# A change to a kernel

A Trainium2 kernel in raw Bass. Each change is traced through the code before it is run; then its result is given, and at the end why.

## The inputs

From the reference program:

~~~python
kernel_name = 'mk_gnn_ffn_d2_gnn_r16_4bb171'
~~~

The reference program's inputs, by name, type and shape:

~~~text
x: float32 [6250, 256]
src: int32 [100000]
dst: int32 [100000]
edge_attr_4: float32 [100000, 4]
edge_weight: float32 [100000]
L0_gnn_W1: float32 [256, 512]
L0_gnn_b1: float32 [512]
L0_gnn_W2: float32 [512, 256]
L0_gnn_b2: float32 [256]
L0_ffn_router_w: float32 [8, 256]
L0_ffn_w1: float32 [8, 256, 256]
L0_ffn_b1: float32 [8, 256]
L0_ffn_w2: float32 [8, 256, 256]
L0_ffn_b2: float32 [8, 256]
L1_gnn_mlp_w: float32 [5, 512, 256]
L1_gnn_mlp_b: float32 [5, 256]
L1_gnn_ew1: float32 [5, 1, 128]
L1_gnn_ew2: float32 [5, 3, 128]
L1_gnn_bn_g: float32 [5, 256]
L1_gnn_bn_b: float32 [5, 256]
L1_ffn_W_gat: float32 [256, 16]
L1_ffn_att_src: float32 [4, 4]
L1_ffn_att_dst: float32 [4, 4]
L1_ffn_b_gat: float32 [16]
L1_ffn_ln_gamma: float32 [16]
L1_ffn_ln_beta: float32 [16]
L1_ffn_W1: float32 [4, 256, 512]
L1_ffn_b1: float32 [4, 512]
L1_ffn_W2: float32 [4, 512, 256]
L1_ffn_b2: float32 [4, 256]
L1_ffn_edge_index: int32 [2, 65536]
~~~

## The kernel

This version passes the check below. Parts that the changes do not touch are left out, as marked.

~~~python
from contextlib import ExitStack
import concourse.bass as bass
from concourse import mybir
F32 = mybir.dt.float32
I32 = mybir.dt.int32
BF16 = mybir.dt.bfloat16
F16 = mybir.dt.float16
F32R = mybir.dt.float32r
ALU = mybir.AluOpType
ACT = mybir.ActivationFunctionType
AX = mybir.AxisListType
ds = bass.ds
P = 128
N, D = 6250, 256
NT = -(-N // P)
NP = NT * P
FB = D // P
# ... lines 18 to 24 left out
GT = 7
NG = NT // GT
GW = GT * P
# ... lines 28 to 34 left out
HEADS, XD = 4, 4
# ... lines 36 to 40 left out
START = 1
# ... lines 42 to 79 left out
    return sum(pairs_in(n) for n in range(l))
def chunks_before(l):
    return sum(chunks_in(n) for n in range(l))
class Chain:
    def __init__(self, eng, sem, base=0):
        self.eng, self.sem, self.n = eng, sem, base
    def __call__(self, ins, wait=True):
        self.n = self.n + 1
        ins.then_inc(self.sem, 1)
        if wait:
            self.eng.wait_ge(self.sem, START + self.n)
def hold(eng):
    eng.nop(nofuse=True)
class Shared:
    pass
class Space:
# ... lines 96 to 101 left out
    def sem(self, name, dma=False, pool_dma=False):
        handle = self.nc.alloc_semaphore(f"{self.name}_{name}")
        if not pool_dma:
            self.sems.append(handle)
        if not (dma or pool_dma):
            self.nc.sync.sem_inc(handle, START)
        return handle
class Sort:
    def __init__(self, sp, sh, T, nchunks, key, rec, row, cw, one, cuts=(), keys=NT, win=None,
# ... lines 111 to 125 left out
        self.after = sp.sb("after", [lanes, nchunks])
# ... lines 127 to 133 left out
        self.link, self.summed, self.turned = sp.sem("link"), sp.sem("summed"), sp.sem("turned")
# ... lines 135 to 143 left out
    def dve_keys(self, nc, dve):
# ... lines 145 to 152 left out
        if self.by_act and self.win is None:
            nc.vector.sem_inc(self.keyed, 1)
        link(nc.vector.memset(self.pos, 0.0))
        link(nc.vector.memset(self.ends[:, 0:1], 0.0))
        if self.win is not None:
            self._mark(nc, dve, link)
            link(nc.vector.tensor_copy(self.by16, self.by))
            if self.by_act:
                nc.vector.sem_inc(self.keyed, 1)
# ... lines 162 to 170 left out
    def dve_places(self, nc, dve):
        sh, parts, before, keys = self.sh, self.parts, self.begun_at, self.by_dve
# ... lines 173 to 187 left out
        nc.vector.sem_inc(self.counted, 1)
        dve.wait_ge(self.summed, START + 1)
# ... lines 190 to 193 left out
        nc.vector.sem_inc(self.ends_done, 1)
# ... lines 195 to 216 left out
    def _place(self, nc, dve, link, t0, t1, more):
        sh, parts, n_t, before = self.sh, self.parts, t1 - t0, link.n
# ... lines 219 to 221 left out
        def placed(w, n):
            done = before + w * per
            for j in range(n):
                dve.wait_ge(self.link, START + done - n + 1 + j)
                nc.vector.tensor_scalar(mask[j], win, sh.wincol[0:parts, ds(w + j, 1)], None,
                                        ALU.is_equal).then_inc(self.link, 1)
            for j in range(n):
                dve.wait_ge(self.link, START + done + 1 + j)
# ... lines 230 to 233 left out
            for j in range(n):
                dve.wait_ge(self.link, START + done + (2 * n + j if j else n + 1))
                hold(dve)
                nc.vector.copy_predicated(pos, mask[j].bitcast(I32), rank[j]).then_inc(self.link, 1)
            for j in range(n if more else 0):
                dve.wait_ge(self.link, START + done + n + j + 1)
# ... lines 240 to 255 left out
        nc.vector.sem_inc(self.part_done, 1)
        return link
    def pe(self, nc, pe):
# ... lines 259 to 261 left out
        nc.tensor.matmul(self.all, sh.ones[0:parts, :], self.count, start=True, stop=True).then_inc(self.summed, 1)
# ... lines 263 to 273 left out
class PackedSort(Sort):
# ... lines 275 to 294 left out
        self.total, self.before = sp.sb("total", [P, 1]), self.sums[:, self.spare + 8:self.spare + 9]
# ... lines 296 to 301 left out
    def _mark(self, nc, dve, link):
# ... lines 303 to 328 left out
        nc.vector.sem_inc(self.totalled, 1)
# ... lines 330 to 340 left out
    def _tables(self, nc, dve, link):
# ... lines 342 to 362 left out
        nc.vector.sem_inc(self.marked, 1)
# ... lines 364 to 372 left out
        nc.vector.sem_inc(self.after_done, 1)
# ... lines 374 to 387 left out
        nc.vector.sem_inc(self.rows_done, 1)
# ... lines 389 to 391 left out
        nc.vector.sem_inc(self.rows_done, 1)
# ... lines 393 to 407 left out
        nc.tensor.matmul(self.before, self.sh.below, self.total, start=True, stop=True).then_inc(self.ranked, 1)
# ... lines 409 to 429 left out
class Scatter:
    def __init__(self, sp, T, row, rec, table, last_lanes=P):
        self.T, self.row, self.rec, self.table, self.last_lanes = T, row, rec, table, last_lanes
# ... lines 433 to 445 left out
    def pool_done(self, pool):
        for h, written in enumerate(self.written):
            pool.wait_ge(written, sum(t // EVERY % RINGS == h for t in range(self.T)) * 16)
# ... lines 449 to 459 left out
    def __init__(self, sp, nchunks, nodes, table, width, place=True):
        self.table, self.width = table, width
# ... lines 462 to 476 left out
class Aggregate:
    def __init__(self, sp, sh, g, edges, cw, agg, agge=None, place=True, by=None):
# ... lines 479 to 512 left out
    def _sums(self, nc, dve, it, i, s, edge_terms):
        for u, w in enumerate(windows_of(nc, mybir.EngineType.DVE, self.cw, i * SU + s * U, U)):
            dve.wait_ge(self.g.used, START + it * SU + (s * U + u + 1 + AHEAD))
            dve.wait_ge(self.added[(u - 1) % U], START + it * S + s + (u > 0))
            to = self.agg[:, :, ds(w * P, P)]
            prod = self.bank[u][:, 0:D].rearrange("p (f n) -> p f n", f=FB)
            nc.vector.tensor_tensor(to, to, prod, ALU.add).then_inc(self.added[u], 1)
# ... lines 520 to 544 left out
class PairAggregate(Aggregate):
# ... lines 546 to 625 left out
    def sp(self, nc, sp, l, edge_terms):
        turns, turn0 = chunks_in(l) // SU, chunks_before(l) // SU
        def relay(i, s):
# ... lines 629 to 633 left out
            nc.sync.sem_inc(self.landed, 1)
        def give(i, s, done):
            sp.wait_ge(self.attr_made, done + START)
# ... lines 637 to 655 left out
class Blocks:
    RING, LEAD = 3, 32
    APART = -(-GCODES // 512) * 512
    def __init__(self, sp, sh, rows, take, table):
        tables = rows[PAIR_ROW:PAIR_ROW + 1, :].bitcast(I32)
        self.sh, self.table = sh, table
# ... lines 662 to 671 left out
        self.stored = [sp.sem(f"stored{j}", dma=True) for j in range(2)]
# ... lines 673 to 707 left out
    def act(self, nc, act):
        act.wait_ge(self.zeroed, START + 1)
        act.wait_ge(self.ready, START + 1)
        for w in range(HK):
            if w % 4 == 0 and w + 1 < HK:
                ends = numbers_of(nc, mybir.EngineType.Activation, self.end, w, min(4, HK - w), HP)
            if w > 1:
                act.wait_ge(self.stored[w % 2], w // 2 * 16)
# ... lines 716 to 724 left out
    def sp(self, nc, sp):
        for w in range(HK):
# ... lines 727 to 729 left out
            sp.dma_start(self.table[w % NT, :, at:at + GCODES], self.kept[w % 2]).then_inc(self.stored[w % 2], 16)
        for j in range(2):
            sp.wait_ge(self.stored[j], len(range(j, HK, 2)) * 16)
class Dense:
# ... lines 734 to 747 left out
    def __init__(self, sp, sh, rows, table, blocks, banks, at_of):
        tables = rows[PAIR_ROW:PAIR_ROW + 1, :].bitcast(I32)
        self.sh, self.table, self.blocks, self.bank = sh, table, blocks, banks
# ... lines 751 to 771 left out
    def load_table(self, nc, act, l, k0, n):
        windows = numbers_of(nc, mybir.EngineType.Activation, self.at, k0, n, NT - 1)
        for k, w in enumerate(windows):
            act.dma_start(self.halves[:, k0 + k, 1, :].bitcast(F32),
                          self.table[ds(w * P, P), 0:D]).then_inc(self.fresh_here, 16)
# ... lines 777 to 828 left out
    def dve(self, nc, dve, l, i, s, settled):
# ... lines 830 to 842 left out
        for g in groups:
            n, at = self.width(g) * P, g * self.SPAN * P
            dve.wait_ge(self.spent, START + d * self.CHUNKS + (g + 1) * HW_N)
            for f in range(FB):
                u = d * self.UNITS + g * FB + f
                bank = self.bank[(g * FB + f) % len(self.bank)][:, 0:n]
                nc.vector.tensor_tensor(bank, bank, self.sh.dinv_row[:, at:at + n], ALU.mult).then_inc(self.scaled, 1)
                dve.wait_ge(self.scaled, START + u + 1)
                to = self.sh.agg[:, f, at:at + n]
                nc.vector.tensor_tensor(to, to, bank, ALU.add).then_inc(self.joined, 1)
                dve.wait_ge(self.joined, START + u + 1)
def group_rows(table, g):
    return table[ds(g * GW, GW), :].rearrange("(t p) d -> p t d", p=P)
class Grow:
    HB1, HB2, PRES, SLOTS1, SLOTS2, HIDS = 4, 2, 3, 3, 4, 4
    LEAD, COST1, COST2 = 64, 5.0, 1.76
    def __init__(self, sp, sh, spare, room, x0, both, x2, first, router, mixture):
        self.sh, self.tok, self.x0, self.both, self.x2 = sh, sh.agg, x0, both, x2
        self.first, self.router, self.mixture = first, router, mixture
        self.w1, self.w2 = sp.sb("w1", [P, XB, FB, self.HB2 * P]), sp.sb("w2", [P, XB * self.HB2, D])
        self.b1, self.b2 = sp.sb("b1", [P, XB * self.HB2]), sp.sb("b2", [P, XB, D])
# ... lines 864 to 866 left out
        hid = [sp.sb(f"hid{j}", [P, self.HB1, GW]) for j in range(2)]
# ... lines 868 to 874 left out
        self.logits, self.share = spare(P, NT, XB), spare(P, NT, XB)
# ... lines 876 to 886 left out
        self.base_here = [sp.sem(f"base_here{j}", dma=True) for j in range(3)]
# ... lines 888 to 898 left out
        self.gate = Shares(sp, self.logits, XB, True, self.share,
                           wide + [spare(P, NT, XB), spare(P, NT), spare(P, NT)])
    def sp(self, nc, sp):
# ... lines 902 to 907 left out
        for g in range(2):
            sp.dma_start(self.acc1[g], group_rows(self.x0, g)).then_inc(self.x_here[g], 16)
# ... lines 910 to 920 left out
        for g in range(NG):
            sp.wait_ge(self.both_done, START + g + 1)
            sp.dma_start(group_rows(self.both, g), self.acc1[g % 2]).then_inc(self.both_stored[g % 2], 16)
            if g + 2 < NG:
                sp.wait_ge(self.both_stored[g % 2], (g // 2 + 1) * 16)
                sp.dma_start(self.acc1[g % 2], group_rows(self.x0, g + 2)).then_inc(self.x_here[g % 2], 16)
        for j in (1, 0):
            sp.wait_ge(self.both_stored[j], len(range(j, NG, 2)) * 16)
        def load(g):
            sp.dma_start(self.acc2[g % 3], group_rows(self.both, g)).then_inc(self.base_here[g % 3], 16)
# ... lines 931 to 934 left out
        for g in range(NG):
            sp.wait_ge(self.added2, START + (g + 1) * XB * GT)
            sp.dma_start(group_rows(self.x2, g), self.acc2[g % 3]).then_inc(self.x2_stored[g % 3], 16)
# ... lines 938 to 943 left out
    def pe(self, nc, pe):
        sh = self.sh
        def up1(g, b):
            for m in range(2):
                k, at = (g * self.HB1 + b) * 2 + m, g * GW + m * HW
# ... lines 949 to 1011 left out
        def up2(n):
# ... lines 1013 to 1015 left out
            for b in range(self.HB2):
                for m in range(2):
                    k, at = (n * self.HB2 + b) * 2 + m, g * GW + m * HW
# ... lines 1019 to 1046 left out
    def reached(self, pool, t):
        first = NT * self.COST1
        work = max(0, t - self.LEAD) / E1T * (first + NG * XB * GT * self.COST2)
        done, n = (self.y1, int(work / self.COST1)) if work < first else (self.y2, int((work - first) / self.COST2))
        if n:
            pool.wait_ge(done, START + n)
    STATS, ROOT, NORMED, TURN = 0, 2, 3, 4
    def act(self, nc, act):
# ... lines 1055 to 1066 left out
        def keep(n):
# ... lines 1068 to 1140 left out
    def dve(self, nc, dve):
# ... lines 1142 to 1181 left out
        for g in range(NG):
            acc, before = self.acc2[g % 3], self.acc2[(g - 1) % 3]
            dve.wait_ge(self.base_here[g % 3], (g // 3 + 1) * 16)
            for e in range(XB):
                for s in range(GT):
                    n, a = (g * XB + e) * GT + s, acc[:, s, :]
                    share = self.share[:, g * GT + s, e:e + 1]
# ... lines 1189 to 1195 left out
                for s in range(GT):
                    n, a = (g * XB + e) * GT + s, acc[:, s, :]
                    share = self.share[:, g * GT + s, e:e + 1]
                    dve.wait_ge(self.based2, START + n + 1)
                    dve.wait_ge(self.y2, START + n + 1)
                    nc.vector.scalar_tensor_tensor(a, self.y[n % self.SLOTS2], share, a, ALU.mult,
# ... lines 1202 to 1207 left out
class Norm:
    def __init__(self, sp, sh, src, normed=None, both=None, tok=None, head=None, head_out=None, add=None,
                 summed=None, depth=2):
        self.sh, self.src, self.normed, self.both, self.tok = sh, src, normed, both, tok
        self.head, self.head_out, self.add, self.summed = head, head_out, add, summed
        self.depth = depth
        self.x, self.xn = [sp.sb(f"x{j}", [P, GT, D]) for j in range(depth)], sp.sb("xn", [P, GT, D])
        self.sum = sp.sb("sum", [P, GT, D]) if both is not None else None
# ... lines 1216 to 1219 left out
        self.link, self.stored = sp.sem("link"), sp.sem("stored")
        self.var_done, self.root_done = sp.sem("var_done"), sp.sem("root_done")
        self.turned, self.xn_done, self.out_done = sp.sem("turned"), sp.sem("xn_done"), sp.sem("out_done")
        self.stores = (normed is not None) + (both is not None) + (summed is not None)
# ... lines 1224 to 1231 left out
        if add is not None:
            self.raw = sp.sb("raw", [P, FB, GW])
# ... lines 1234 to 1236 left out
    def groups(self, eng, group):
# ... lines 1238 to 1241 left out
    def sp(self, nc, sp):
        def load(g, j):
            sp.dma_start(self.x[j % self.depth], group_rows(self.src, g)).then_inc(self.here[j % self.depth], 16)
        def load_next(g, j):
            done = g + (2 - self.depth)
            sp.wait_ge(self.stored, START + done * (16 * self.stores))
            hold(sp)
            sp.wait_ge(self.out_done, START + done)
            hold(sp)
            load(g + 1, j + 1)
        def store(g, j):
            if self.summed is not None:
# ... lines 1254 to 1257 left out
                sp.dma_start(group_rows(self.summed, g), self.x[j % self.depth]).then_inc(self.stored, 16)
            sp.wait_ge(self.out_done, START + g + 1)
            hold(sp)
            if self.normed is not None:
                sp.dma_start(group_rows(self.normed, g), self.xn).then_inc(self.stored, 16)
            if self.both is not None:
                sp.dma_start(group_rows(self.both, g), self.sum).then_inc(self.stored, 16)
# ... lines 1265 to 1272 left out
        sp.wait_ge(self.stored, START + NG * 16 * self.stores)
    PER = 3
    def dve(self, nc, dve):
        def group(g, j, i, last):
# ... lines 1277 to 1296 left out
            if self.normed is not None or self.both is not None:
                dve.wait_ge(self.stored, START + g * (16 * self.stores))
# ... lines 1299 to 1305 left out
            if self.both is not None:
                nc.vector.tensor_tensor(self.sum, x, self.xn, ALU.add).then_inc(self.out_done, 1)
            else:
                nc.vector.sem_inc(self.out_done, 1)
# ... lines 1310 to 1348 left out
    def act(self, nc, act):
        for g in range(0, NG):
            if self.add is not None:
                act.wait_ge(self.add_turned, START + g * GT)
                for f in range(FB):
                    ins = nc.scalar.activation(self.raw[:, f, :], self.add[:, f, ds(g * GW, GW)], ACT.Identity,
# ... lines 1355 to 1366 left out
class LastNorm:
    BUFS = 3
    def __init__(self, sp, sh, src, head, h16, known, summed, table, take):
        self.sh, self.src, self.head, self.h16, self.summed, self.table = sh, src, head, h16, summed, table
        self.att, self.row, self.prod, self.node, self.low = known
        self.x = [take(P, GT, D) for _ in range(self.BUFS)]
        two = lambda name, shape: [sp.sb(f"{name}{j}", shape) for j in range(2)]
        self.xn, self.raw = [take(P, GT, D) for _ in range(2)], [take(P, FB, GW) for _ in range(2)]
# ... lines 1375 to 1378 left out
        self.here = [sp.sem(f"here{j}", dma=True) for j in range(self.BUFS)]
        self.rows_stored = sp.sem("rows_stored", dma=True)
        self.stored = [sp.sem(f"stored{j}", dma=True) for j in range(self.BUFS)]
# ... lines 1382 to 1386 left out
    def sp(self, nc, sp, head, att, weights):
        def load(g):
            j = g % self.BUFS
            if g >= self.BUFS:
                sp.wait_ge(self.stored[j], g // self.BUFS * 16)
                sp.wait_ge(self.xn_done, START + (g - self.BUFS + 1) * GT)
                hold(sp)
            sp.dma_start(self.x[j], group_rows(self.src, g)).then_inc(self.here[j], 16)
        def store_rows(g):
            sp.wait_ge(self.row_ready, START + g + 1)
            hold(sp)
            sp.dma_start(group_rows(self.table, g), self.row[:, g * GT:(g + 1) * GT, :]).then_inc(self.rows_stored, 16)
        load(0)
        sp.dma_start(self.head, head.rearrange("(f p) m -> p f m", p=P)).then_inc(self.head_here, 16)
        load(1)
        for n, of in enumerate(att):
            sp.dma_start(self.att[:, n, :], of.partition_broadcast(P)).then_inc(self.att_here, 16)
        load(2)
        for g in range(NG):
            sp.wait_ge(self.added, START + (g + 1) * GT)
            hold(sp)
            sp.dma_start(group_rows(self.summed, g), self.x[g % self.BUFS]).then_inc(self.stored[g % self.BUFS], 16)
            if g and g + 2 < NG:
                load(g + 2)
            if g > 1:
                store_rows(g - 2)
            weights(sp, g)
        store_rows(NG - 2)
        store_rows(NG - 1)
        for j in range(self.BUFS):
            sp.wait_ge(self.stored[j], len(range(j, NG, self.BUFS)) * 16)
        sp.wait_ge(self.rows_stored, NG * 16)
    def act(self, nc, act):
        def apply(g):
            if g > 1:
                act.wait_ge(self.add_turned, START + (g - 1) * GT)
            for f in range(FB):
                ins = nc.scalar.activation(self.raw[g % 2][:, f, :], self.sh.h[:, f, g * GW:(g + 1) * GW], ACT.Identity,
# ... lines 1425 to 1479 left out
    def dve(self, nc, dve):
        link = Chain(dve, self.link)
        def add(g):
            x = self.x[g % self.BUFS]
            dve.wait_ge(self.here[g % self.BUFS], (g // self.BUFS + 1) * 16)
# ... lines 1485 to 1488 left out
        def spread(g):
            j, x = g % 2, self.x[g % self.BUFS]
# ... lines 1491 to 1502 left out
        def normalise(g):
            j, x = g % 2, self.x[g % self.BUFS]
# ... lines 1505 to 1512 left out
        def rows(g):
# ... lines 1514 to 1519 left out
            nc.vector.sem_inc(self.head_used, 1)
            for n, to in ((0, row[:, :, 0:HEADS]), (1, self.node[:, here, 0:HEADS])):
                link(nc.vector.tensor_tensor(prod, h16, across(n), ALU.mult))
                link(nc.vector.tensor_reduce(to, by_head(prod), AX.X, ALU.add))
# ... lines 1524 to 1542 left out
class Degree:
    COLS = 16
    STEPS = -(-E1T // COLS)
    def __init__(self, sp, sh, win, rec, out):
# ... lines 1547 to 1558 left out
        self.stored = sp.sem("stored", dma=True)
# ... lines 1560 to 1584 left out
    def act_step(self, nc, act, i):
        j, n, t = i % 2, self.columns(i), i * self.COLS
        act.wait_ge(self.made, START + i)
        for away, numbers, of in ((self.away_win, self.sh.wincol[:, 0:NT], self.win), (self.away, self.sh.iota, self.place)):
            for c in range(n):
                ins = nc.scalar.activation(away[:, c, :], numbers, ACT.Square, bias=of[:, t + c:t + c + 1], scale=-1.0)
# ... lines 1591 to 1594 left out
        for to, away in ((self.in_win[j], self.away_win), (self.in_place[j], self.away)):
            ins = nc.scalar.activation(to[:, 0:n, :], away[:, 0:n, :], ACT.Relu, bias=self.sh.ones[:, 0:1], scale=-1.0)
# ... lines 1597 to 1602 left out
    def sp(self, nc, sp):
        sp.wait_ge(self.dinv_done, START + 1)
        sp.dma_start(self.out, self.dinv).then_inc(self.stored, 16)
        sp.wait_ge(self.stored, 16)
class LayerWeights:
# ... lines 1608 to 1619 left out
    def sp(self, nc, sp):
        mlp_w, mlp_b, ew1, ew2, bn_g, bn_b = self.d
        self.mix(sp, 0)
        for to, src in ((self.b, mlp_b), (self.bn_g, bn_g), (self.bn_b, bn_b)):
            sp.dma_start(to, src.rearrange("l (f p) -> p (l f)", p=P),
# ... lines 1625 to 1632 left out
class Layers:
# ... lines 1634 to 1638 left out
    def __init__(self, sp, sh, scat, edges, pairs, table, blocks, given):
        self.sh, self.scat, self.given, self.table = sh, scat, given, table
# ... lines 1641 to 1653 left out
        self.own, tabled = sp.ps("own", [P, FB, 512]), sp.ps("tabled", [P, 2, 512])
# ... lines 1655 to 1663 left out
        self.stored = [sp.sem(f"stored{n}") for n in range(3)]
# ... lines 1665 to 1677 left out
    def sp(self, nc, sp):
        nc.sync.sem_inc(self.begun, 1)
        for l in range(LAYERS):
            words = D if l else TW
            for t0, t1, n in self.STORES:
# ... lines 1683 to 1685 left out
                sp.dma_start(self.table[t0 * P:t1 * P, 0:words].rearrange("(t p) d -> p t d", p=P),
                             self.rows[:, at:at + t1 - t0, 0:words]).then_inc(self.stored[n], 16)
# ... lines 1688 to 1692 left out
    def act(self, nc, act):
# ... lines 1694 to 1711 left out
        for l in range(LAYERS):
# ... lines 1713 to 1715 left out
            def h_free(l=l):
                act.wait_ge(self.own_done, START + self.own_base(l + 1))
                for n in range(3):
                    act.wait_ge(self.stored[n], START + (l + 1) * (self.STORED[n] * 16))
# ... lines 1720 to 1739 left out
    def pool(self, nc, pool):
# ... lines 1741 to 1744 left out
        for l in range(LAYERS):
            for n in range(3):
                pool.wait_ge(self.stored[n], START + (l + 1) * (self.STORED[n] * 16))
# ... lines 1748 to 1752 left out
    def pe(self, nc, pe):
        sh = self.sh
        nc.tensor.sem_inc(self.g.used, AHEAD)
        nc.tensor.sem_inc(self.a.edge_added, U)
# ... lines 1757 to 1773 left out
        def own(l, m):
            pe.wait_ge(self.own_added, START + self.own_base(l) + m)
            hold(pe)
            for o in range(FB):
                for kk in range(FB):
                    ins = nc.tensor.matmul(self.own[:, o, 0:HW], self.w[:, kk, o * P:(o + 1) * P],
                                           sh.h[:, kk, ds(m * HW, HW)], start=(kk == 0),
                                           stop=(l == 0 and kk == FB - 1))
                if l:
                    ins = nc.tensor.matmul(self.own[:, o, 0:HW], self.ewm[:, o * P:(o + 1) * P],
# ... lines 1784 to 1794 left out
        for l in range(LAYERS):
# ... lines 1796 to 1798 left out
            for i in range(self.a.turns_in(l)):
                for s in range(S):
                    self.a.pe_set(nc, pe, l, i, s, l == 0)
                    m = self.own_at(l, i, s)
                    if m is not None:
                        own(l, m)
# ... lines 1805 to 1814 left out
    def dve(self, nc, dve):
# ... lines 1816 to 1821 left out
        def node_rows(l):
            per = [0, 0, 0]
            for t0, t1, n in self.STORES:
                if l or t0 >= self.RING:
                    dve.wait_ge(self.stored[t0 // GT % 2], START + (l * self.STORED[t0 // GT % 2] +
                                                                   max(0, t0 // GT // 2)) * 16)
                if l and t0 // GT == 0:
                    dve.wait_ge(self.stored[2], START + l * 16)
# ... lines 1830 to 1839 left out
        def add_own(at, m):
# ... lines 1841 to 1843 left out
            nc.vector.tensor_tensor(here, here, self.own[:, :, 0:HW], ALU.add).then_inc(self.own_added, 1)
# ... lines 1845 to 1866 left out
        for l in range(LAYERS):
            node_rows(l)
            dve.wait_ge(self.cleared, START + (l + 1) * self.TILES)
            for n in range(3):
                dve.wait_ge(self.stored[n], START + (l + 1) * (self.STORED[n] * 16))
# ... lines 1872 to 1902 left out
class Shares:
    def __init__(self, sp, v, E, all_first, share, tiles=None):
        self.v, self.E, self.all_first, self.share = v, E, all_first, share
# ... lines 1906 to 1909 left out
    def dve(self, nc, dve, link):
# ... lines 1911 to 1920 left out
        link(nc.vector.scalar_tensor_tensor(self.share, self.rank, 1.5, self.ex, ALU.is_lt, ALU.mult))
        link(nc.vector.tensor_reduce(self.total, self.share, AX.X, ALU.add))
        link(nc.vector.tensor_scalar(self.total, self.total, 1e-12, None, ALU.max))
        link(nc.vector.reciprocal(self.total, self.total))
        link(nc.vector.tensor_tensor(self.share, self.share, wide(self.total), ALU.mult))
# ... lines 1926 to 1928 left out
EARLY, BESIDE = 3, 4
MAXIMA = [(e, g) for g in range(NG) for e in range(EARLY) if e < 2 or g < BESIDE - 1] + [(2, BESIDE - 1)]
SUMS = [(2, g) for g in range(BESIDE, NG)] + [(3, g) for g in range(BESIDE)]
LAST = [(3, g) for g in range(BESIDE, NG)]
ORDER = MAXIMA + SUMS + LAST
class Tail:
    EARLY, ALL = EARLY, XD
    STORED = EARLY * NG
    AT = {unit: n for n, unit in enumerate(ORDER)}
    HB = 4
    SETS = NC2 // U
    PER = SETS // NG
    UP, DOWN = 2 * HB, GT
    UNIT = UP + DOWN
# ... lines 1943 to 1948 stand in the diff
    assert STEPS * V * NG == NC2 and STEPS == len(NEAR) == len(FAR)
    assert PER * NG == SETS and PER % S == 0 and len(SUMS) == NG
    def __init__(self, sp, sh, h16, table, edges, cw, share, known, weights, spent, ys, room, base, out, hots):
        self.base, self.out, self.hots = base, out, hots
        self.sh, self.h16, self.table, self.edges, self.cw = sh, h16, table, edges, cw
        self.share, self.ys = share, ys
# ... lines 1955 to 1957 left out
        flat = sh.agg.rearrange("p f n -> p (f n)")
        self.all = flat[:, 0:NC2 * AW].rearrange("p (c w) -> p c w", w=AW)
        self.hid = room[:, 0:self.HB * GW].rearrange("p (b n) -> p b n", b=self.HB)
        self.keep = room[:, self.HB * GW:(self.HB + FB) * GW].rearrange("p (t d) -> p t d", t=GT)
        group_tile = lambda whole, n: whole[:, n * GT * D:(n + 1) * GT * D].rearrange("p (t d) -> p t d", t=GT)
# ... lines 1963 to 1968 stand in the diff
        self.rows = [sp.sb(f"rows{s}", [P, U, GAW]) for s in range(S)]
        self.att, self.row, self.prod, self.node, self.low = known
        self.top = sp.sb("top", [P, NT, HEADS])
        self.sums = sp.sb("sums", [P, NT, AW])
        self.cold = [sp.sb(f"cold{j}", [P, U, P], BF16) for j in range(2)]
# ... lines 1974 to 1987 left out
        early = room[0:3, self.HB * GW:(self.HB + FB) * GW]
        self.b2q = early.bitcast(BF16)[:, 0:self.ALL * 3 * D].rearrange("p (e q d) -> p e q d", e=self.ALL, q=3)
        self.b2r = flat[0:3, NC2 * AW:NC2 * AW + self.ALL * D].rearrange("p (e d) -> p e d", e=self.ALL)
        self.b2p = sp.sb("b2s", [P, self.ALL, D], BF16)
# ... lines 1992 to 1998 left out
        self.acc = sp.ps("acc", [P, 1024])
        self.bank = [sp.ps("bank", [P, 512]), self.acc[:, 0:512]]
# ... lines 2001 to 2005 left out
        self.whole = self.acc[:, self.FROM:self.FROM + NT * AW].rearrange("p (t c) -> p t c", c=AW)
# ... lines 2007 to 2018 left out
        self.y_done, self.y_kept, self.y_stored = sp.sem("y_done"), sp.sem("y_kept"), sp.sem("y_stored")
        self.self_low, self.self_ex = sp.sem("self_low"), sp.sem("self_ex")
        self.var_done, self.root_done = sp.sem("var_done"), sp.sem("root_done")
        self.gate = Shares(sp, sp.sb("scores", [P, NT, XD]), XD, False, share)
# ... lines 2023 to 2025 left out
    def sp(self, nc, sp):
        w1, w2 = self.last_weights
        ended = {}
        for k in range(self.SETS):
            for at, n in self.pieces(k):
                if n == self.UNIT - 1:
                    ended[k] = at
        def store(at):
            e, g = ORDER[at]
            sp.wait_ge(self.y_kept, START + (at + 1) * GT)
            hold(sp)
            sp.dma_start(group_rows(self.ys[e], g), self.keep).then_inc(self.y_stored, 16)
        def load_hots(k):
            sp.wait_ge(self.hot_stored[k % 2], (k // 2 + 1) * 16)
            if k >= self.HOTS:
                sp.wait_ge(self.paid, START + k - self.HOTS + 1)
            hold(sp)
            sp.dma_start(self.hot[k % self.HOTS].rearrange("p u n -> p (u n)"), self.hots[k]).then_inc(
                self.hot_here[k % self.HOTS], 16)
        for k in range(self.SETS):
# ... lines 2046 to 2052 left out
            if k == self.SETS - 6:
                sp.wait_ge(self.pre_done, START + (self.AT[1, NG - 1] + 1) * self.UP)
# ... lines 2055 to 2057 left out
        for e, weight, of in ((0, w1.rearrange("(f p) h -> p f h", p=P), self.w1), (1, w2.rearrange("(b p) d -> p b d", p=P),
                                                                                   self.w2)):
            sp.wait_ge(self.y_done, START + (self.AT[e, NG - 1] + 1) * GT)
            hold(sp)
            sp.dma_start(of[self.EARLY], weight).then_inc(self.late, 16)
        for k in range(self.ALL_STEPS):
            if k + self.HOTS < self.ALL_STEPS:
                load_hots(k + self.HOTS)
            at = len(MAXIMA) + k // self.STEPS - 1
            if k % self.STEPS == 1 and len(MAXIMA) <= at < self.STORED:
# ... lines 2068 to 2073 stand in the diff
        def load_base(g):
            if g >= bufs:
                sp.wait_ge(self.out_stored[g % bufs], g // bufs * 16)
                hold(sp)
# ... lines 2078 to 2085 stand in the diff
        sp.wait_ge(self.split, START + (self.ALL_STEPS - 1) * 4 + 1)
        hold(sp)
        load_old(0)
        load_base(1)
        load_old(1)
        sp.wait_ge(self.paid, START + self.ALL_STEPS)
# ... lines 2092 to 2107 stand in the diff
            sp.dma_start(self.out[at + whole * P:at + rows, :],
                         self.sum[last][0:rest, whole, :]).then_inc(self.out_stored[last], 16)
        for k in range(bufs):
            sp.wait_ge(self.out_stored[k], (len(range(k, NG, bufs)) + (1 if rest and k == last else 0)) * 16)
    def pool(self, nc, pool):
        nc.gpsimd.memset(self.sel_f, 1.0).then_inc(self.consts, 1)
        nc.gpsimd.iota(self.of_head_i, [[-1, HEADS]], base=0, channel_multiplier=1).then_inc(self.made, 1)
        pool.wait_ge(self.consts, START + 1)
        nc.gpsimd.affine_select(out=self.sel_f, in_=self.sel_f, compare_op=ALU.is_ge, fill=0.0, base=0,
                                pattern=[[-TRI, U], [0, P]], channel_multiplier=1).then_inc(self.consts, 1)
        pool.wait_ge(self.consts, START + 2)
        nc.gpsimd.affine_select(out=self.sel_f, in_=self.sel_f, compare_op=ALU.is_ge, fill=0.0, base=TRI - 1,
                                pattern=[[TRI, U], [0, P]], channel_multiplier=-1).then_inc(self.made, 1)
        nodes = lambda c: self.edges.bitcast(I32)[:, c, 0:1]
        for i in range(0, self.SETS // S):
            for s in range(S):
# ... lines 2124 to 2127 left out
                for u in range(U):
                    c = (i * S + s) * U + u
                    nc.gpsimd.indirect_dma_start(
                        out=self.rows[s][:, u, :], out_offset=None, in_=self.table,
                        in_offset=bass.IndirectOffsetOnAxis(ap=nodes(c), axis=0)).then_inc(self.here[s], 16)
    def last_y(self, t):
        return self.sh.h[:, :, t * P:(t + 1) * P]
    def landed(self, eng, g, j):
        eng.wait_ge(self.here[j % S], (g * (self.PER // S) + j // S + 1) * (16 * U))
    def act(self, nc, act):
# ... lines 2138 to 2152 left out
        def make_hots(k):
# ... lines 2154 to 2157 left out
            to = self.turned[j][:, k % 2 * U:(k % 2 + 1) * U, :]
            nc.scalar.activation(to, self.cold[k % 2], ACT.Copy, bias=1.0, scale=-1.0).then_inc(self.hot_made, 1)
        def experts(pieces):
            for at, n in pieces:
# ... lines 2162 to 2169 left out
                else:
                    t = n - self.UP
                    if t == 0 and at < self.STORED:
                        act.wait_ge(self.y_stored, START + at * 16)
                    act.wait_ge(self.y_done, START + at * GT + t + 1)
                    to, y = self.keep[:, t, :], self.y[t % 2][:, 0:D]
                    if e == self.EARLY:
                        to, y = self.last_y(g * GT + t), y.rearrange("p (f n) -> p f n", f=FB)
                    nc.scalar.copy(to, y).then_inc(self.y_kept, 1)
# ... lines 2179 to 2222 left out
        late = [(self.AT[unit], n) for unit in LAST for n in range(self.UNIT)]
# ... lines 2224 to 2229 left out
    def pe(self, nc, pe):
# ... lines 2231 to 2249 left out
        def up(at, n):
# ... lines 2251 to 2255 left out
            for f in range(FB):
                ins = nc.tensor.matmul(self.pre[n % 2][:, 0:HW], self.w1[e][:, f, b * P:(b + 1) * P],
                                       sh.h[:, f, ds(g * GW + m * HW, HW)], start=(f == 0), stop=(f == FB - 1))
# ... lines 2259 to 2261 left out
        def down(at, t):
# ... lines 2263 to 2265 left out
            pe.wait_ge(self.y_kept, START + at * GT + max(0, t - 1))
# ... lines 2267 to 2322 left out
        def pay(k, found, u):
            if u == 0:
                pe.wait_ge(self.pay_done, START + k + 1)
            for q in range(3):
                ins = nc.tensor.matmul(self.acc[:, ds(found[u] * AW + self.FROM, AW)], self.hot[k % self.HOTS][:, u, :],
# ... lines 2328 to 2330 left out
        def group(g, found):
            at = len(MAXIMA) + g
            if ORDER[at][0] == self.EARLY:
# ... lines 2334 to 2363 left out
        for unit in LAST:
            for n in range(self.UNIT):
                piece(self.AT[unit], n)
    def _max(self, nc, dve, c, w, red):
        dve.wait_ge(self.reduced, START + c + 2)
        dve.wait_ge(self.maxed, START + c)
        to = self.top[:, ds(w, 1), :]
        nc.vector.tensor_tensor(to, to, red, ALU.max).then_inc(self.maxed, 1)
    def dve(self, nc, dve):
# ... lines 2373 to 2397 left out
        nc.vector.sem_inc(self.reduced, 1)
        nc.vector.sem_inc(self.consts, 1)
# ... lines 2400 to 2429 left out
        nc.vector.memset(self.acc, 0.0).then_inc(self.cleared, 1)
# ... lines 2431 to 2513 left out
        link(nc.vector.reciprocal(mean, mean))
        link(nc.vector.tensor_tensor(self.prod, self.prod, over, ALU.mult))
        link(nc.vector.tensor_tensor(self.prod, self.prod, across(3), ALU.mult))
        link(nc.vector.tensor_tensor(self.prod, self.prod, across(4), ALU.add))
        link(nc.vector.tensor_reduce(self.gate.v, self.prod.rearrange("p t (h x) -> p t x h", h=HEADS), AX.X, ALU.add))
# ... lines 2519 to 2543 stand in the diff
        self.x = [sp.sb(f"x{j}", [P, D]) for j in range(2)]
        self.turn = sp.ps("turn", [P, 512])[:, 0:D]
        self.here = [sp.sem(f"here{j}", dma=True) for j in range(2)]
        self.turned, self.added = sp.sem("turned"), sp.sem("added")
    def sp(self, nc, sp):
        def load(t, j, n):
            sp.wait_ge(self.turned, START + t - 1) if n is None else sp.wait_ge(self.turned, START)
            hold(sp)
            sp.dma_start(self.x[j], self.table[ds(t * P, P), :]).then_inc(self.here[j], 16)
# ... lines 2553 to 2567 left out
    def dve(self, nc, dve, t):
        dve.wait_ge(self.turned, START + t + 1)
        hold(dve)
        to = self.sh.agg[:, :, ds(t * P, P)]
        nc.vector.tensor_tensor(to, to, self.turn.rearrange("p (f n) -> p f n", f=FB), ALU.add).then_inc(self.added, 1)
class Spread:
# ... lines 2574 to 2618 left out
    def _codes(self, nc, link):
# ... lines 2620 to 2629 left out
        nc.vector.sem_inc(self.coded, 1)
# ... lines 2631 to 2661 left out
def program(nc, x, src, dst, edge_attr_4, edge_weight, L0_gnn_W1, L0_gnn_b1, L0_gnn_W2, L0_gnn_b2, L0_ffn_router_w,
# ... lines 2663 to 2665 left out
    table = lambda name, shape: nc.dram_tensor(name, shape, F32, kind="Internal").ap()
    x0, xn0, both1, x2, x3 = (table(n, [NP, D]) for n in ("x0", "xn0", "both1", "x2", "x3"))
    listA, listC, listD = (table(n, [P * c, r]) for n, c, r in
                           (("listA", NC1, RA), ("listC", NQ, RC), ("listD", NC2, RD)))
    dinv = table("dinv", [NT, P])
    nodesC, nodesD = table("nodesC", [NP, TW]), table("nodesD", [NP, GAW])
    blocks = nc.dram_tensor("blocks", [NT, P, HCODES], F16, kind="Internal").ap()
    hots = nc.dram_tensor("hots", [Tail.ALL_STEPS, P, V * P], BF16, kind="Internal").ap()
    parts_y = [table(f"part_y{e}", [NP, D]) for e in range(Tail.EARLY)]
    lanes = lambda lst: lst.rearrange("(p c) w -> p (c w)", p=P)
    with ExitStack() as whole:
# ... lines 2677 to 2727 left out
        def setup(space):
# ... lines 2729 to 2735 left out
            stored, listA_here = sp_.sem("stored", dma=True), sp_.sem("listA_here", dma=True)
            const, padded, recs, ready = (sp_.sem(n) for n in ("const", "padded", "recs", "ready"))
            ended = sp_.sem("ended")
            def load(sp, to, of, done):
                whole, rest = of[0:E1W * P], of[E1W * P:E1]
                if len(of.shape) == 1:
                    sp.dma_start(to[:, 0:E1W], whole.rearrange("(p t) -> p t", p=P)).then_inc(done, 16)
                    sp.dma_start(to[0:E1R, E1W:E1T], rest.rearrange("(p t) -> p t", t=1)).then_inc(done, 16)
                else:
                    sp.dma_start(to[:, 0:E1W, :], whole.rearrange("(p t) w -> p t w", p=P)).then_inc(done, 16)
                    sp.dma_start(to[0:E1R, E1W, :], rest).then_inc(done, 16)
            with nc.Block() as block:
                @block.sync
                def _(sp):
# ... lines 2750 to 2761 left out
                    sp.dma_start(x0[0:N, :], x).then_inc(stored, 16)
                    sp.wait_ge(padded, START + 4)
                    hold(sp)
                    sp.dma_start(x0[N:NP, :], zero).then_inc(stored, 16)
                    for pad, lst in zip(pads[1:], (listC, listD)):
                        sp.dma_start(lanes(lst), pad.rearrange("p c w -> p (c w)")).then_inc(stored, 16)
                    sp.wait_ge(stored, 4 * 16)
# ... lines 2769 to 2866 left out
        def first_sums(space):
# ... lines 2868 to 2874 left out
            with nc.Block() as block:
# ... lines 2876 to 2903 left out
                def _(pe):
                    nc.tensor.sem_inc(g.used, AHEAD)
# ... lines 2906 to 3025 left out
        def last_mixture(space):
            sp_ = space("gat")
            share = sp_.sb("share", [P, NT, XD])
            with ExitStack() as part:
# ... lines 3030 to 3040 left out
                with ExitStack() as part1:
# ... lines 3042 to 3044 left out
                    def weights(sp, g):
# ... lines 3046 to 3049 left out
                        elif g == NG - 2:
                            sp.dma_start(b1, L1_ffn_b1[0:Tail.ALL].rearrange("e (b p) -> p (e b)", p=P),
                                         allow_slow_non_contiguous=True).then_inc(here, 16)
                            sp.dma_start(b2, L1_ffn_b2[0:Tail.ALL].partition_broadcast(3)).then_inc(here, 16)
# ... lines 3054 to 3057 left out
                    with nc.Block() as block:
                        @block.sync
                        def _(sp):
# ... lines 3061 to 3064 left out
                            sp.wait_ge(here, (2 + 2 * Tail.EARLY) * 16)
                        @block.gpsimd
                        def _(pool):
                            scatD.pool(nc, pool, GROW_D + SPREAD_D + BUILD_D + FIRST_D + sum(PER_D), E2T)
                            scatD.pool_done(pool)
                            nc.gpsimd.sem_inc(listed, 1)
# ... lines 3071 to 3123 left out
~~~

## The check

Each version is built for the chip and then run in the instruction-level simulator with its race detector on. The run must end, and the outputs must be finite and agree with the reference within bounds. A version can fail by a data race, a semaphore race, a deadlock, NaN or inf, wrong values, a read of memory that it has not written, or a refusal by the build. The simulator fills memory that was never written with NaN and refuses most reads of bytes that still belong to an earlier tile.

## Change 1, to the kernel above

~~~diff
--- before.py
+++ after.py
@@ -1943,6 +1943,7 @@
     STEPS = NC2 // (V * NG)
     ALL_STEPS = NC2 // V
     HOTS = 4
+    BY_POOL = 2
     FROM = 512 % AW
     NEAR = [0, 2, 3, 5, 6, None, 9, 11, 12, 14]
     FAR = [1, None, 4, None, 7, 8, 10, None, 13, None]
@@ -1963,6 +1964,8 @@
         self.old = [[group_tile(flat, 2 * n + j) for j in range(2)] for n in range(self.EARLY)]
         self.sum = [self.keep, group_tile(flat, 2 * self.EARLY), group_tile(spent, 0)]
         self.late, self.part_added, self.summed = sp.sem("late", dma=True), sp.sem("part_added"), sp.sem("summed")
+        self.pool_part_added, self.pool_summed = sp.sem("pool_part_added"), sp.sem("pool_summed")
+        self.shared = sp.sem("shared")
         self.base_here = [sp.sem(f"base_here{j}", dma=True) for j in range(len(self.sum))]
         self.old_here = [sp.sem(f"old_here{j}", dma=True) for j in range(2)]
         self.out_stored = [sp.sem(f"out_stored{j}", dma=True) for j in range(len(self.sum))]
@@ -2068,6 +2071,11 @@
                 store(at)
         sp.wait_ge(self.y_stored, START + self.STORED * 16)
         self.sp_sum(nc, sp)
+    def groups_summed(self, eng, n):
+        eng.wait_ge(self.summed, START + n * (GT - self.BY_POOL))
+        hold(eng)
+        eng.wait_ge(self.pool_summed, START + n * self.BY_POOL)
+        hold(eng)
     def sp_sum(self, nc, sp):
         rows, bufs = self.out.shape[0] - (NG - 1) * GW, len(self.sum)
         whole, rest = rows // P, rows % P
@@ -2078,8 +2086,7 @@
             sp.dma_start(self.sum[g % bufs], group_rows(self.base, g)).then_inc(self.base_here[g % bufs], 16)
         def load_old(g):
             if g > 1:
-                sp.wait_ge(self.summed, START + (g - 1) * GT)
-                hold(sp)
+                self.groups_summed(sp, g - 1)
             for e in range(self.EARLY):
                 sp.dma_start(self.old[e][g % 2], group_rows(self.ys[e], g)).then_inc(self.old_here[g % 2], 16)
         load_base(0)
@@ -2092,16 +2099,14 @@
         hold(sp)
         load_base(2)
         for g in range(NG - 1):
-            sp.wait_ge(self.summed, START + (g + 1) * GT)
-            hold(sp)
+            self.groups_summed(sp, g + 1)
             sp.dma_start(group_rows(self.out, g), self.sum[g % bufs]).then_inc(self.out_stored[g % bufs], 16)
             if g + 2 < NG:
                 load_old(g + 2)
             if g + bufs < NG:
                 load_base(g + bufs)
         at, last = (NG - 1) * GW, (NG - 1) % bufs
-        sp.wait_ge(self.summed, START + NG * GT)
-        hold(sp)
+        self.groups_summed(sp, NG)
         sp.dma_start(self.out[at:at + whole * P, :].rearrange("(t p) d -> p t d", p=P),
                      self.sum[last][:, 0:whole, :]).then_inc(self.out_stored[last], 16)
         if rest:
@@ -2519,25 +2524,40 @@
         link(nc.vector.tensor_scalar(self.gate.v, self.gate.v, 1.0 / HEADS, None, ALU.mult))
         self.gate.dve(nc, dve, link)
         self.dve_sum(nc, dve)
+    def rows_here(self, eng, g):
+        eng.wait_ge(self.base_here[g % len(self.sum)], (g // len(self.sum) + 1) * 16)
+        eng.wait_ge(self.old_here[g % 2], (g // 2 + 1) * 16 * self.EARLY)
+        eng.wait_ge(self.y_kept, START + (self.AT[self.EARLY, g] + 1) * GT)
+        hold(eng)
+    def term(self, g, n, s):
+        t, to = g * GT + s, self.sum[g % len(self.sum)][:, s, :]
+        if n < self.EARLY:
+            return self.old[n][g % 2][:, s, :], self.share[:, t, n:n + 1], to
+        return self.last_y(t), self.share[:, t, n:n + 1], to.rearrange("p (f n) -> p f n", f=FB)
     def dve_sum(self, nc, dve):
-        terms = self.ALL
+        nc.vector.sem_inc(self.shared, 1)
+        terms, own = self.ALL, GT - self.BY_POOL
         for g in range(NG):
-            acc = self.sum[g % len(self.sum)]
-            dve.wait_ge(self.base_here[g % len(self.sum)], (g // len(self.sum) + 1) * 16)
-            dve.wait_ge(self.old_here[g % 2], (g // 2 + 1) * 16 * self.EARLY)
-            dve.wait_ge(self.y_kept, START + (self.AT[self.EARLY, g] + 1) * GT)
-            hold(dve)
+            self.rows_here(dve, g)
             for n in range(terms):
-                for s in range(GT):
-                    t, to = g * GT + s, acc[:, s, :]
+                for s in range(own):
                     if n:
-                        dve.wait_ge(self.part_added, START + (g * (terms - 1) + n - 1) * GT + s + 1)
-                    if n < self.EARLY:
-                        of, done = self.old[n][g % 2][:, s, :], self.part_added
-                    else:
-                        of, done, to = self.last_y(t), self.summed, to.rearrange("p (f n) -> p f n", f=FB)
-                    nc.vector.scalar_tensor_tensor(to, of, self.share[:, t, n:n + 1], to, ALU.mult,
-                                                   ALU.add).then_inc(done, 1)
+                        dve.wait_ge(self.part_added, START + (g * (terms - 1) + n - 1) * own + s + 1)
+                    of, share, to = self.term(g, n, s)
+                    nc.vector.scalar_tensor_tensor(to, of, share, to, ALU.mult, ALU.add).then_inc(
+                        self.part_added if n < self.EARLY else self.summed, 1)
+    def pool_sum(self, nc, pool):
+        pool.wait_ge(self.shared, START + 1)
+        terms, own = self.ALL, self.BY_POOL
+        for g in range(NG):
+            self.rows_here(pool, g)
+            for n in range(terms):
+                for s in range(own):
+                    if n:
+                        pool.wait_ge(self.pool_part_added, START + (g * (terms - 1) + n - 1) * own + s + 1)
+                    of, share, to = self.term(g, n, GT - own + s)
+                    nc.gpsimd.scalar_tensor_tensor(to, of, share, to, ALU.mult, ALU.add).then_inc(
+                        self.pool_part_added if n < self.EARLY else self.pool_summed, 1)
 class AddTurned:
     def __init__(self, sp, sh, table):
         self.sh, self.table = sh, table
~~~

### Trace

1. The hunks in order.
 - Hunk 1 adds the class constant `BY_POOL = 2` to `Tail`.
 - Hunk 2 allocates three compute semaphores: `pool_part_added`, `pool_summed` and `shared`. Each is made by `sp.sem` without `dma`, so each is raised to `START` = 1.
 - Hunk 3 adds `groups_summed(eng, n)`, with two waits, on `summed` and on `pool_summed`.
 - Hunk 4 uses it in `load_old` in place of the wait on `summed`.
 - Hunk 5 uses it before each store of `self.out` and before the last store.
 - Hunk 6 adds `rows_here` and `term`, cuts `dve_sum` to `own` = 5 of the 7 slots of each group, adds `sem_inc(self.shared, 1)` on the Vector queue, and adds `pool_sum`, which takes slots 5 and 6.

2. Constants. N = 6250 and P = 128 give NT = 49. GT = 7 gives NG = 7. `ALL` = XD = 4 and `EARLY` = 3, so `terms` = 4. `len(self.sum)` = 3, so `bufs` = 3.

3. The Vector half, counted by hand.
 - For g = 0, n = 0, s = 0..4 there is no wait on `part_added`, and five increments take it to 1 + 5 = 6.
 - For n = 1, s = 0 the wait is START + (0 + 0)·5 + 0 + 1 = 2, met by the first increment. For s = 4 it is 6, met by the fifth.
 - For n = 2, s = 0 the wait is 1 + 5 + 1 = 7, met by the sixth increment.
 - For n = 3, s = 4 the wait is 1 + 2·5 + 5 = 16. Fifteen increments in the group give 16.
 - For g = 3, n = 1, s = 0 the wait is 1 + 9·5 + 1 = 47. Three groups of 15 leave 46, and the first increment of group 3 gives 47.
 - For g = 6, n = 3, s = 4 the wait is 1 + (18 + 2)·5 + 5 = 106. The total is 1 + 7·15 = 106.
 The multiplier `own` agrees with the new increment rate, so every read of an accumulator slot waits on the write before it.

4. `summed` receives five increments per group, from the n = 3 terms. `groups_summed` asks for START + n·(7 − 2) = 1 + 5n. For n = 1 that is 6, and for n = 7 it is 36 = 1 + 35. This half is consistent. Whether a left-out line also waits on `Tail.summed` cannot be read here.

5. `term` against the removed lines. For n < 3 it gives `self.old[n][g % 2][:, s, :]`, `self.share[:, t, n:n + 1]` and the plain accumulator slot. For n = 3 it gives `self.last_y(t)` and the rearranged `to`. These are the operands of the old code, with t = g·7 + s. In `rows_here` the three thresholds are those of the old loop. The Vector instructions for slots 0..4 are unchanged in shape, dtype and memory.

6. `nc.vector.sem_inc(self.shared, 1)` stands after `self.gate.dve(nc, dve, link)`. The last instruction of the gate goes through `link`, the form `Chain` has, whose default is `wait=True`. On that reading the sequencer holds until `share` is written before it increments. The increment is therefore a sound signal to another engine. The question then is which instruction consumes it.

7. The consumer is the first line of `pool_sum`: `pool.wait_ge(self.shared, START + 1)`. Is `pool_sum` ever traced? The candidates are `Tail.pool`, some other `Tail` method, and the block in `last_mixture` that builds the Tail.
 - `Tail.pool` is printed to its end. Its last statement is the `nc.gpsimd.indirect_dma_start(...)` with `.then_inc(self.here[s], 16)` inside the loop over i, s and u, and `def last_y` follows it directly.
 - Its only gap, lines 2124 to 2127, lies inside the loop and belongs to the passing version, where the name `pool_sum` did not exist.

8. Could a diff hunk insert the call out of sight? The line offsets settle that. Hunk 5 begins at old 2092, new 2099, and its net change is minus two lines, so the offset after it is +5. Hunk 6 begins at old 2519, new 2524, also +5. Nothing is inserted between them, which covers the whole of `Tail.pool`. After hunk 6 the diff ends, so the block in `last_mixture` is also untouched. The unseen lines are lines of the earlier version and cannot name a method that this change introduces. `dve_sum` does not call it either. So `pool_sum` is defined and never emits an instruction.

9. Consequence for `pool_summed`. Its only increments are the START increment at allocation and the `then_inc` inside `pool_sum`. It stays at 1 for the whole phase.

10. The SP queue in `sp_sum`, in order.
 - `load_base(0)`, `load_old(0)`, `load_base(1)` and `load_old(1)` contain no `pool_summed` wait, because `load_old` calls `groups_summed` only for g > 1.
 - `load_base(2)` follows after the `paid` wait.
 - At g = 0 of the store loop, `self.groups_summed(sp, 1)` first waits `summed` ≥ 1 + 1·5 = 6. Vector delivers this from group 0.
 - It then waits `pool_summed` ≥ START + 1·2 = 3. The value is 1, and no instruction on any queue raises it.
 SP stops there. The stores of group 0 and the following `load_old(2)` are never issued.

11. What the others do. Vector finishes the five slots of groups 0 and 1. For g = 2 `rows_here` waits `old_here[0]` ≥ (1 + 1)·16·3 = 96, while only `load_old(0)` has raised it, to 48. Vector stops too. Pool has ended its Tail work, since nothing in its stream mentions `shared`.

12. Could another fault come before this stop? Slots 5 and 6 of `self.sum` hold only the base rows, which would be wrong values if stored, but no store is issued. No race is created: the remaining Vector accesses are a subset of the old ones under the same waits. The uncalled `nc.gpsimd.scalar_tensor_tensor` is never built, so its legality on Pool does not matter. Three more semaphores could only fail at a count limit. The Trainium skill, in its overview of the chip, gives 256 per NeuronCore, and the number alive here cannot be formed from the printed lines. No SBUF or PSUM tile is added.

13. Weighing. The missing call is certain on every schedule: SP waits for `pool_summed` to reach 3 and nothing increments it. A semaphore shortage at build is only possible, and nothing printed points to it. The forecast is a hang at the first `groups_summed(sp, 1)`.

Verdict before the run: it deadlocks (chance of passing: 2 in 100).

### Result

The version deadlocked.

~~~text
DeadlockException: Deadlock detected!
simulate(): machine quiescent with 5 timeline(s) still parked — deadlock:
  Core 0: SP is stuck at I-201727 (EventSemaphore, just before kernel.py:2103): gat_att_pool_summed (Sem187) is 1 and must be >= 3. Everything found on this core that adds to it has run; SP I-201115 (EventSemaphore) is the last in program order.
  Core 0: DVE is stuck at I-233574 (EventSemaphore, just before kernel.py:2547): gat_att_old_here0 (Sem192) is 48 and must be >= 96. SP I-201733 (DMACopy, kernel.py:2091) would add 16, but comes 4 instructions after I-201727, where SP is stuck; 8 more instructions would add to it.
  Core 0: ACT is stuck at I-233772 (EventSemaphore, just after kernel.py:2183): barrier_Pool_Activation_PE_DVE_SP_release (Sem97) is 0 and must be >= 1. PL I-233781 (EventSemaphore) would add 4, but comes 1 instruction after I-233780, where PL is stuck; 1 more instruction would add to it.
  Core 0: PL is stuck at I-233780 (EventSemaphore, just after kernel.py:2135): barrier_Pool_Activation_PE_DVE_SP_gather (Sem96) is 2 and must be >= 4. ACT I-233785 (Drain) would add 1, but comes 1 instruction after I-233772, where ACT is stuck; 5 more instructions would add to it.
  Core 0: PE is stuck at I-233774 (EventSemaphore, just after kernel.py:2275): barrier_Pool_Activation_PE_DVE_SP_release (Sem97) is 0 and must be >= 1. PL I-233781 (EventSemaphore) would add 4, but comes 1 instruction after I-233780, where PL is stuck; 1 more instruction would add to it.
~~~

## Trying a fix

Steps 7 to 10 found it: `gat_att_pool_summed` is 1 against 3 on SP at `groups_summed(sp, 1)`, since `pool_sum` is never called. DVE's `gat_att_old_here0` at 48 against 96 is step 11. The repair must call it at the end of `Tail.pool`, after the gathers.

~~~diff
--- before.py
+++ after.py
@@ -2136,4 +2136,5 @@
                         out=self.rows[s][:, u, :], out_offset=None, in_=self.table,
                         in_offset=bass.IndirectOffsetOnAxis(ap=nodes(c), axis=0)).then_inc(self.here[s], 16)
+        self.pool_sum(nc, pool)
     def last_y(self, t):
         return self.sh.h[:, :, t * P:(t + 1) * P]
~~~

Pool then adds 2 to `pool_summed` per group, 1 + 2n for n groups, as `groups_summed` asks. `pool_part_added` rises by 6 per group, matching multiplier 3 times `own` = 2. `shared`, `base_here`, `old_here` and `y_kept` cover the operands, and SP reloads only after both engines' counts. The semaphores already fitted. What remains is whether the build accepts `scalar_tensor_tensor` on Pool, never traced before, and left-out lines touching the same memory. A pass is likely. Chance of passing: 86 in 100.

The patched version was refused by the build.

~~~text
ValueError: I-203911: Engine Pool is invalid for TensorScalarPtr instruction. Must be DVE. A scalar_tensor_tensor runs only on the Vector engine (DVE), and the compiler refuses the program. Use nc.vector.scalar_tensor_tensor
  line 3109, in last_mixture: @block.gpsimd
  line 3111, in _: tail.pool(nc, pool)
  line 2138, in pool: self.pool_sum(nc, pool)
  line 2560, in pool_sum: nc.gpsimd.scalar_tensor_tensor(to, of, share, to, ALU.mult, ALU.add).then_inc(
~~~

### A second try, on top of the first

The first fault is repaired as far as the trace goes: `self.pool_sum(nc, pool)` is now built, and a fault that the missing call had hidden shows. Step 12 left it open. At I-203911 the build refuses `nc.gpsimd.scalar_tensor_tensor(to, of, share, to, ALU.mult, ALU.add)`: it is a TensorScalarPtr instruction, which only DVE may run. The change copied the Vector form onto Pool, and this is its only printed use there. A repair that keeps slots 5 and 6 on Pool must use instructions it has. Two `tensor_tensor` instructions do it: multiply `of` by `share`, read with step 0 over `of`'s free dimensions, in place, then add `of` to `to`. The in-place write is safe if no left-out line reads these slots again. The add reads the product, so the sum needs a wait between them; `Chain` on `pool_part_added` gives it.

~~~diff
--- before.py
+++ after.py
@@ -2551,13 +2551,18 @@
         pool.wait_ge(self.shared, START + 1)
         terms, own = self.ALL, self.BY_POOL
+        link = Chain(pool, self.pool_part_added)
         for g in range(NG):
             self.rows_here(pool, g)
             for n in range(terms):
                 for s in range(own):
-                    if n:
-                        pool.wait_ge(self.pool_part_added, START + (g * (terms - 1) + n - 1) * own + s + 1)
                     of, share, to = self.term(g, n, GT - own + s)
-                    nc.gpsimd.scalar_tensor_tensor(to, of, share, to, ALU.mult, ALU.add).then_inc(
-                        self.pool_part_added if n < self.EARLY else self.pool_summed, 1)
+                    wide = bass.AP(tensor=share.tensor, offset=share.offset,
+                                   ap=[share.ap[0]] + [[0, k] for k in of.shape[1:]])
+                    link(nc.gpsimd.tensor_tensor(of, of, wide, ALU.mult))
+                    added = nc.gpsimd.tensor_tensor(to, to, of, ALU.add)
+                    if n < self.EARLY:
+                        link(added)
+                    else:
+                        added.then_inc(self.pool_summed, 1)
 class AddTurned:
     def __init__(self, sp, sh, table):
~~~

For slots 5 and 6 Pool's compute is now only `tensor_tensor`. `pool_part_added` rises 14 per group, each step waited for by `Chain`, and `pool_summed` still rises 2. The products overwrite `old` slots that SP reloads only after `groups_summed`, and `last_y` tiles that this sum reads last. No tile or semaphore is added. The risks are the hand-built step-0 pattern and a left-out reader of `sh.h`; the first weighs more, and a pass remains more likely than not. Chance of passing: 77 in 100.

The patched version passed the check.

The run confirms both repairs: the call lets `pool_summed` rise, and Pool's `tensor_tensor` pair with the step-0 operand builds and gives values within bounds; the patched version was not run on a chip. It cures both faults and keeps the split. `Chain` orders more than needed: slot 6 waits for slot 5, which the change let overlap. Waits per slot would restore that. Slots 5 and 6 of `old` and the matching `last_y` tiles lose their values.

## Why change 1 failed

The first rule comes from the code and the message: a wait needs an increment that some queue issues, and a method that nothing calls issues none. Before the change the Vector queue, which did all seven slots, raised the only semaphore that `sp_sum` waited on for them. A chip would be expected to hang too (not run): the skill page on hangs lists unsatisfiable semaphore waits as a cause.

The second rule comes from the build's message: `scalar_tensor_tensor` is a Vector instruction, so work moved to Pool has to be written in instructions that Pool has.

The trace in hindsight. Steps 7 to 10 decided it, and step 11's values are also confirmed. Recounted: 6, 16, 47 and 106 for `part_added`, 6 and 36 for `summed`, and the +5 offset between hunks 5 and 6.

Step 6 rested on a left-out line for the form of `link`, and step 4 left open other waits on `summed`; neither matters to the stop. The doubt over the semaphore count is settled for the build, since the program was simulated. The legality of `nc.gpsimd.scalar_tensor_tensor`, which step 12 could set aside while no such instruction was emitted, was settled by the first try: the build refuses it.

To carry over. When a change moves part of a loop to another engine in a new method and makes other queues wait on that method's semaphore, look for the call that emits it; the offsets of the diff's hunks can show whether one could have been inserted in lines not printed. Then check that the new engine has each instruction moved: a method that is never called hides such a refusal.
